# A change to a kernel

A Trainium2 kernel in raw Bass. Each change is traced through the code before it is run; then its result is given, and at the end why.

## The inputs

From the reference program:

~~~python
kernel_name = 'mk_gnn_ffn_d2_gnn_r32_d12b84'
~~~

The reference program's inputs, by name, type and shape:

~~~text
x: float32 [3125, 256]
src: int32 [50000]
dst: int32 [50000]
edge_type_8: int32 [50000]
L0_gnn_weight: float32 [8, 256, 256]
L0_gnn_gamma: float32 [256]
L0_gnn_beta: float32 [256]
L0_ffn_W_fx: float32 [256, 512]
L0_ffn_b_fx: float32 [512]
L0_ffn_W_x: float32 [256, 512]
L0_ffn_b_x: float32 [512]
L0_ffn_W_slice: float32 [64, 64]
L0_ffn_b_slice: float32 [64]
L0_ffn_W_q: float32 [64, 64]
L0_ffn_W_k: float32 [64, 64]
L0_ffn_W_v: float32 [64, 64]
L0_ffn_W_out: float32 [512, 256]
L0_ffn_b_out: float32 [256]
L0_ffn_temperature: float32 [1, 8, 1, 1]
L1_gnn_Wl1: float32 [256, 256]
L1_gnn_bl1: float32 [256]
L1_gnn_Wr1: float32 [256, 256]
L1_gnn_Wl2: float32 [256, 256]
L1_gnn_bl2: float32 [256]
L1_gnn_Wr2: float32 [256, 256]
L1_gnn_Wl3: float32 [256, 256]
L1_gnn_bl3: float32 [256]
L1_gnn_Wr3: float32 [256, 256]
L1_ffn_gate_w: float32 [256, 16]
L1_ffn_gate_b: float32 [16]
L1_ffn_w1: float32 [16, 256, 512]
L1_ffn_b1: float32 [16, 512]
L1_ffn_w2: float32 [16, 512, 256]
L1_ffn_b2: float32 [16, 256]
L1_ffn_gamma: float32 [256]
L1_ffn_beta: float32 [256]
~~~

## The kernel

This version passes the check below. Parts that the changes do not touch are left out, as marked.

~~~python
from contextlib import ExitStack, contextmanager
import concourse.bass as bass
from concourse import mybir
FP32 = mybir.dt.float32
I32 = mybir.dt.int32
U32 = mybir.dt.uint32
ALU = mybir.AluOpType
ACT = mybir.ActivationFunctionType
AX = mybir.AxisListType.X
P = 128
D = 256
KD = D // P
N = 3125
T = -(-N // P)
LAST = N - (T - 1) * P
NP = T * P
E = 50000
R = 8
EC = -(-E // P)
EK = -(-EC // P)
EP, EF = 125, 400
RING = 16
GROUP = RING // 2
PAIRS = -(-(EC + T - 1) // RING) * RING
ROUNDS = PAIRS // RING
HEADS, HD = 8, 64
INNER = HEADS * HD
HP = INNER // P
SCALE = HD ** -0.5
LAYERS = 3
# ... lines 31 to 33 left out
ETILES = (N * TOPK + X16 * (P - 1)) // P
EPS = 1e-5
NOWHERE = -1.0e6
class Chain:
    def __init__(self, eng, sem):
        self.eng, self.sem, self.n, self.shift = eng, sem, 0, 0
# ... lines 40 to 48 left out
    def loop(self, start, end, per):
        before, at = self.shift, self.n
        with self.eng.Fori(start, end) as i:
            self.shift = (i - start) * per + before
            yield i
            assert self.n - at == per, (self.n - at, per)
        self.shift, self.n = before, at + per * (end - start)
def node_tiles(eng, body, chain=None, per=0):
    body(0, 0, 0)
    body(1, 0, 1)
    loop = chain.loop(1, T // 2, 2 * per) if chain else eng.Fori(1, T // 2)
    with loop as i:
        body(2 * i, i, 0)
        body(2 * i + 1, i, 1)
    body(T - 1, T // 2, 0)
def first_use(t):
    return isinstance(t, int) and t < 2
def gnn_ffn_moe_program(nc, A, out):
    ctx = ExitStack()
    sems = {}
    def sem(name):
        if name not in sems:
            sems[name] = ctx.enter_context(nc.semaphore(name))
        return sems[name]
    def sb(name, shape, dt=FP32):
        return ctx.enter_context(nc.sbuf_tensor(name, shape, dt))
    with ctx:
        projected = nc.dram_tensor("projected", (NP * R, D), FP32)
        nodes = nc.dram_tensor("nodes", (NP, D), FP32)
# ... lines 78 to 82 left out
        acc = sb("acc", [P, (T + 1) * (D + 1)])
        accv = acc[:, :].rearrange("p (t d) -> p t d", d=D + 1)
        sw = sb("sw", [P, T * INNER])
        swv = sw[:, :].rearrange("p (t d) -> p t d", d=INNER)
        rows = sb("rows", [P, RING, D + 1])
        ident = sb("ident", [P, P])
        before = sb("before", [P, P])
        ones = sb("ones", [P, P])
        inv_n = sb("inv_n", [P, P])
        iota = sb("iota", [P, PAIRS + 2])
        pidx = sb("pidx", [P, EK])
        eps = sb("eps", [P, 1])
        onehot = sb("onehot", [P, 4, P])
        pair_dst = sb("pair_dst", [P, PAIRS + 2])
        pair_row0 = sb("pair_row0", [P, PAIRS], I32)
        pair_row = sb("pair_row", [P, PAIRS], I32)
# ... lines 99 to 104 stand in the diff
        hT = sb("hT", [P, 2, 4, P])
        wide = sb("wide", [P, 8, D])
        gamma_b, beta_b, bout_b, gf_b, bf_b = (wide[:, j, :] for j in range(5))
        bl_b = wide[:, 5:8, :]
        col = sb("col", [P, 4, D])
        w_fx = sb("w_fx", [P, KD, INNER])
        w_out = sb("w_out", [HD, HEADS, D])
        wc = sb("wc", [P, KD, INNER])
        bc = sb("bc", [P, INNER])
        sage_w = sb("sage_w", [P, LAYERS * 4, D])
        gate_w = sb("gate_w", [P, KD, X16])
        smalls = sb("smalls", [P, 640])
        small_i = sb("small_i", [P, 6, 32], I32)
        small_f = sb("small_f", [P, 10, 32])
        flag = sb("flag", [P, 1], I32)
# ... lines 120 to 135 left out
        def carve(tile, start, shape, dt=FP32):
            n = 1
            for s in shape[1:]:
                n *= s
            v = tile[0:shape[0], start:start + n]
            return (v.bitcast(dt) if dt != FP32 else v), start + n
# ... lines 142 to 186 left out
        tnT, a = carve(acc, a, [P, KD * INNER])
        tnT = tnT.rearrange("p (k n) -> p k n", k=KD)
        norm_row, a = carve(acc, a, [1, INNER])
        slice_t, a = carve(acc, a, [HD, INNER])
        q_t, a = carve(acc, a, [HD, INNER])
        k_t, a = carve(acc, a, [HD, INNER])
        v_s, a = carve(acc, a, [HD, INNER])
        attn, a = carve(acc, a, [HD, INNER])
        attn_t, o_t = q_t, k_t
        mid, a = carve(acc, a, [P, HP * D])
        mid = mid.rearrange("p (g d) -> p g d", g=HP)
        b_fx, a = carve(acc, a, [1, INNER])
        odd = wc[0:HD, :, :].rearrange("p k n -> p (k n)").rearrange("p (g d) -> p g d", g=HP)
        assert a <= (T + 1) * (D + 1), a
        sw_stage, a = carve(acc, 0, [P, 2 * INNER])
# ... lines 202 to 215 stand in the diff
        w2 = w2.rearrange("p (s k d) -> p s k d", s=2, k=KF)
        hidden, a = carve(sw, a, [P, 2 * KF * P])
# ... lines 218 to 235 left out
        ent_row, a = carve(sw, a, [P, ENTRIES], I32)
        ent_row2, a = carve(sw, a, [P, ENTRIES], I32)
        ent_tok, a = carve(sw, a, [P, ENTRIES], I32)
# ... lines 239 to 246 left out
        tile_xi, a = carve(sw, a, [P, ETILES], I32)
        slot_tok, a = carve(sw, a, [P, ETILES], I32)
        assert a <= T * INNER, a
        ps = [ctx.enter_context(nc.psum_tensor(f"bank{j}", [P, 512], FP32)) for j in range(8)]
# ... lines 251 to 257 stand in the diff
        @block.sync
        def _(sp):
# ... lines 260 to 308 left out
            table = projected.ap().rearrange("(t p r) d -> t p (r d)", p=P, r=R)
            def store_projected(t, use, slot):
                sp.wait_ge(sem("proj_copied"), t + 1)
                sp.dma_start(table[bass.ds(t, 1), :, :].rearrange("a p n -> p (a n)"), proj[:, slot, :])\
                    .then_inc(sem(f"proj_stored{slot}"), 16)
            node_tiles(sp, store_projected)
# ... lines 315 to 318 left out
            sp.wait_ge(sem("h_ready"), 2 * T)
            sp.dma_start(b_fx, A["L0_ffn_b_fx"].unsqueeze(0)).then_inc(sem("b_fx_in"), 16)
# ... lines 321 to 331 stand in the diff
            sp.dma_start(slots.ap().rearrange("(p c) a -> p (c a)", p=P), slot_tok)\
                .then_inc(sem("slots_cleared"), 16)
            for j in range(RING):
                sp.wait_ge(sem(f"rows_in{j}"), scattered(j))
# ... lines 336 to 338 left out
            def load_expert(c, use, slot):
                e = sp.value_load(tile_xi[0:1, bass.ds(c, 1)], min_val=0, max_val=X16 - 1)
                if not first_use(c):
# ... lines 342 to 372 left out
        def _(pool):
# ... lines 374 to 387 left out
            def stage(t, slot, out_, tile, ready, used):
                if ready:
                    pool.wait_ge(*ready)
                if not first_use(t):
                    pool.wait_ge(*used)
                pool.nop(nofuse=True)
                pool.tensor_copy(out_, tile[:, bass.ds(t, 1), 0:out_.shape[1]].rearrange("p a n -> p (a n)"))\
                    .then_inc(sem("tile_staged"), 1)
            node_tiles(pool, lambda t, use, slot: stage(
                t, slot, h_stage1[:, slot, :], h, (sem("h_ready"), t + 1), (sem("transposed"), t - 1)))
            pool.wait_ge(sem("flag_ready"), 1)
            late = pool.value_load(flag[0:1, 0:1], min_val=0, max_val=E)
            with pool.If(late > 0):
# ... lines 401 to 408 left out
                with pool.Fori(0, EF) as c:
# ... lines 410 to 414 left out
                    pool.indirect_dma_start(out=in_order.ap(), out_offset=bass.IndirectOffsetOnAxis(ap=fone_idx, axis=0),
                                            in_=fone_pay, in_offset=None).then_inc(sem("f_moved"), 16)
# ... lines 417 to 427 left out
            pool.memset(onehot[:, 0, 0:1], 0.0).then_inc(sem("edges_ready"), 1)
            pool.wait_ge(sem("edges_ready"), 1)
# ... lines 430 to 437 stand in the diff
                    pool.nop(nofuse=True)
                    pool.tensor_copy(staged[:, g, :], index[:, bass.ds(t, GROUP)]).then_inc(sem("staged"), 1)
# ... lines 440 to 459 stand in the diff
                pool.wait_ge(sem("sw_ready"), t + 1)
                pool.nop(nofuse=True)
# ... lines 462 to 467 left out
            with pool.Fori(1, T // 2) as i:
# ... lines 469 to 473 left out
            keep_weights(T - 1, 0)
            pool.wait_ge(sem("sw_kept"), T)
# ... lines 476 to 493 stand in the diff
            pool.memset(slot_tok, 0).then_inc(sem("slots_set"), 1)
            pool.wait_ge(sem("toks"), 1)
            pool.wait_ge(sem("places"), 1)
            pool.wait_ge(sem("slots_cleared"), 16)
            def scatter(j0, m, parts, g, before_):
                for k in before_:
                    pool.wait_ge(*k)
                pool.nop(nofuse=True)
                pool.tensor_copy(staged[0:parts, g, 0:m], ent_row[0:parts, bass.ds(j0, m)])\
                    .then_inc(sem("staged"), 1)
                pool.tensor_copy(staged_tok[0:parts, g, 0:m], ent_tok[0:parts, bass.ds(j0, m)])\
                    .then_inc(sem("staged"), 1)
            def send(g, m, parts):
                for k in range(m):
                    pool.indirect_dma_start(
                        out=slots.ap(), out_offset=bass.IndirectOffsetOnAxis(ap=staged[0:parts, g, k:k + 1], axis=0),
                        in_=staged_tok[0:parts, g, k:k + 1], in_offset=None,
                    ).then_inc(sem(f"rows_in{g * GROUP + k}"), 16)
            for g in range(2):
                scatter(g * GROUP, GROUP, P, g, ())
                n += 2
                pool.wait_ge(sem("staged"), n)
                send(g, GROUP, P)
            with pool.Fori(1, 3) as i:
                for g in range(2):
                    scatter(i * RING + g * GROUP, GROUP, P, g,
                            [(sem(f"rows_in{g * GROUP + k}"), 16 * i + edge_rows) for k in range(GROUP)])
                    pool.wait_ge(sem("staged"), (i - 1) * 4 + (n + 2 * g + 2))
                    pool.nop(nofuse=True)
                    send(g, GROUP, P)
            n += 8
            scatter(3 * RING, TOPK, LAST, 0, [(sem(f"rows_in{k}"), edge_rows + 48) for k in range(GROUP)])
            n += 2
# ... lines 527 to 533 stand in the diff
            n += 2 * (ETILES // RING)
            pool.wait_ge(sem("y_stored0"), 16 * (ETILES // 2))
            pool.wait_ge(sem("y_stored1"), 16 * (ETILES // 2))
            pool.wait_ge(sem("x_used"), ETILES)
            gathers(0, expert_rows.ap(), ent_posi, "combined", 0, [n])
            with pool.Fori(1, 3) as i:
                gathers(i, expert_rows.ap(), ent_posi, "combined", 0, [n + i * 2])
            n += 6
            pool.wait_ge(sem("combined"), 2 * RING + GROUP)
            pool.tensor_copy(staged[:, 0, 0:TOPK], ent_posi[:, 3 * RING:3 * RING + TOPK]).then_inc(sem("staged"), 1)
            pool.wait_ge(sem("staged"), n + 1)
            for k in range(TOPK):
                pool.indirect_dma_start(
                    out=rows[:, k, 0:D], out_offset=None, in_=expert_rows.ap(),
                    in_offset=bass.IndirectOffsetOnAxis(ap=staged[:, 0, k:k + 1], axis=0),
                ).then_inc(sem(f"rows_in{k}"), 16)
        @block.scalar
        def _(act):
# ... lines 552 to 556 left out
            def project(t, use, slot):
# ... lines 558 to 560 left out
                act.copy(hT[:, slot, 0:KD, :], ps[slot][:, 0:D].rearrange("p (k n) -> p k n", k=KD))\
                    .then_inc(sem("hT_ready"), 1)
                if not first_use(t):
                    act.wait_ge(sem(f"proj_stored{slot}"), 16 * use)
                for j in range(4):
                    act.wait_ge(sem("p_mm"), t * 4 + (j + 1))
                    ins = act.copy(proj[:, slot, j * 512:(j + 1) * 512], ps[2 + j][:, :])
# ... lines 568 to 571 left out
            node_tiles(act, project)
            for m in range(6):
                act.wait_ge(sem("sage_tp"), m + 1)
                act.copy(sage_w[:, 2 * m:2 * m + 2, :], ps[m % 2][:, :].rearrange("p (k n) -> p k n", k=KD))\
                    .then_inc(sem("sage_done"), 1)
            for k in range(KD):
# ... lines 578 to 583 stand in the diff
            act.activation(col[:, 0, :], ps[5][:, 0:D], ACT.Sqrt, bias=eps[:, 0:1]).then_inc(sem("bn_sd"), 1)
            root(1)
            def scores(t, use, slot):
                act.wait_ge(sem("transposed"), t + (SCORES + 1))
                act.copy(hT[:, slot, 0:KD, :], ps[slot][:, 0:D].rearrange("p (k n) -> p k n", k=KD))\
                    .then_inc(sem("hT_ready"), 1)
                act.wait_ge(sem("l_shifted"), t + 1)
                v = swv[:, bass.ds(t, 1), :].rearrange("p a n -> p (a n)")
                act.activation(v, v, ACT.Exp).then_inc(sem("l_exp"), 1)
            node_tiles(act, scores)
            for k in range(KD):
                act.wait_ge(sem("tn_tp"), k + 1)
                act.copy(tnT[:, k, :], ps[k][:, :]).then_inc(sem("s_evac"), 1)
            act.wait_ge(sem("tn_tp"), 3)
            act.copy(norm_row, ps[2][0:1, :]).then_inc(sem("s_evac"), 1)
            act.wait_ge(sem("st_mm"), 1)
            act.copy(slice_t, ps[3][0:HD, :]).then_inc(sem("s_evac"), 1)
            for j, tile in enumerate((q_t, k_t, v_s)):
                act.wait_ge(sem("qkv_mm"), j + 1)
                act.copy(tile, ps[j][0:HD, :]).then_inc(sem("s_evac"), 1)
            act.wait_ge(sem("attn_shifted"), 1)
            act.activation(attn, attn, ACT.Exp, scale=SCALE).then_inc(sem("attn_exp"), 1)
            act.wait_ge(sem("attn_tp"), 1)
            act.copy(attn_t, ps[4][0:HD, :]).then_inc(sem("s_evac"), 1)
            act.wait_ge(sem("o_mm"), 1)
            act.copy(o_t, ps[5][0:HD, :]).then_inc(sem("s_evac"), 1)
            for g in range(HP):
                act.wait_ge(sem("m_mm"), g + 1)
                act.copy(mid[0:HD, g, :], ps[g][0:HD, 0:D]).then_inc(sem("mid_even"), 1)
                ins = act.copy(odd[:, g, :], ps[g][0:HD, D:2 * D])
# ... lines 614 to 616 left out
            def spread(t, use, slot):
                act.wait_ge(sem("transposed"), t + (SPREAD + 1))
                act.copy(hT[:, slot, :, :], ps[slot][:, :].rearrange("p (k n) -> p k n", k=4))\
# ... lines 620 to 634 stand in the diff
                act.copy(hT[:, slot, 0:KD, :], ps[slot][:, 0:D].rearrange("p (k n) -> p k n", k=KD))\
                    .then_inc(sem("hT_ready"), 1)
            node_tiles(act, gate_tile)
            act.wait_ge(sem("gate_diff"), 1)
            act.activation(gate_t[:, 1, :], gate_t[:, 0, :], ACT.Exp).then_inc(sem("gate_exp"), 1)
            def x_copy(c, slot):
                act.wait_ge(sem("x_used"), c + 1)
                act.copy(hT[:, slot, 0:KD, :], ps[slot][:, 0:D].rearrange("p (k n) -> p k n", k=KD))\
                    .then_inc(sem("hT_ready"), 1)
            def expert_act(c, slot, last=False):
                if not last:
# ... lines 646 to 652 left out
            with act.Fori(0, ETILES // 2 - 1) as i:
# ... lines 654 to 656 left out
            expert_act(ETILES - 1, 1, last=True)
            root(4)
        @block.tensor
        def _(pe):
            pe.wait_ge(sem("ident_ready"), 1)
            pe.wait_ge(sem("const"), 6)
            pe.wait_ge(sem("cum_ready"), 1)
            pe.matmul(ps[6][:, 0:T + 2], ones[0:EP, :], cum, start=True, stop=True).then_inc(sem("tot_mm"), 1)
            pe.matmul(ps[7][:, 0:T + 2], before[0:EP, :], cum, start=True, stop=True).then_inc(sem("tot_mm"), 1)
            def tile_of(v, t):
                return v[:, bass.ds(t, 1), :].rearrange("p a n -> p (a n)")
            def transpose_h(t, slot, stage, phase):
                pe.wait_ge(sem("tile_staged"), t + (phase + 1))
                for k in range(KD):
                    ins = pe.transpose(ps[slot][:, k * P:(k + 1) * P], stage[:, slot, k * P:(k + 1) * P], ident[:, :])
                ins.then_inc(sem("transposed"), 1)
            pe.wait_ge(sem("w_rel_in"), 32)
            def project(t, use, slot):
                if not (isinstance(t, int) and t == T - 1):
                    transpose_h(t + 1, 1 - slot, h_stage1, 0)
                pe.wait_ge(sem("hT_ready"), t + 1)
                for j in range(4):
                    if not (isinstance(t, int) and t == 0):
                        pe.wait_ge(sem("p_evac"), t * 4 + (j - 3))
                    for k in range(KD):
                        ins = pe.matmul(ps[2 + j][:, :], hT[:, slot, k, :], w_rel_mm[:, k, j * 512:(j + 1) * 512],
# ... lines 683 to 685 left out
            node_tiles(pe, project)
# ... lines 687 to 713 left out
            for w in range(2):
                for k in range(EK):
# ... lines 716 to 723 stand in the diff
                        pe.wait_ge(sem("pair_added"), t - 3)
                    pe.wait_ge(sem(f"rows_in{k}"), r * (16 * ROUNDS) + (i * 16 + 16))
                    pe.matmul(ps[4 + k % 4][:, 0:D + 1], onehot[:, k % 4, :], rows[:, k, :],
                              start=True, stop=True).then_inc(sem("pair_done"), 1)
            def gather_edges(r):
                pair_sums(0, r, isinstance(r, int))
                with pe.Fori(1, ROUNDS) as i:
                    pair_sums(i, r, False)
            pe.wait_ge(sem("pair_tables"), 1)
            gather_edges(0)
            pe.wait_ge(sem("pair_added"), PAIRS)
            def column_mean(bank, v, done, last):
                pe.matmul(bank, inv_n[:, :], v[:, 0, 0:D], start=True, stop=False)
                with pe.Fori(1, T - 1) as t:
                    pe.matmul(bank, inv_n[:, :], tile_of(v, t)[:, 0:D], start=False, stop=False)
                pe.matmul(bank, inv_n[0:last, :], v[0:last, T - 1, 0:D], start=False, stop=True)\
                    .then_inc(sem(done), 1)
# ... lines 741 to 752 left out
            def scores(t, use, slot):
                if not (isinstance(t, int) and t == T - 1):
                    transpose_h(t + 1, 1 - slot, h_stage2, SCORES)
                pe.wait_ge(sem("hT_ready"), t + (SCORES + 1))
# ... lines 757 to 823 left out
            def transpose_sw(t, slot):
                pe.wait_ge(sem("tile_staged"), t + (SPREAD + 1))
                for g in range(HP):
                    ins = pe.transpose(ps[slot][:, g * P:(g + 1) * P], sw_stage[:, slot, g * P:(g + 1) * P],
                                       ident[:, :])
                ins.then_inc(sem("transposed"), 1)
            def spread(t, use, slot):
                if not (isinstance(t, int) and t == T - 1):
                    transpose_sw(t + 1, 1 - slot)
                pe.wait_ge(sem("hT_ready"), t + (SPREAD + 1))
                if not first_use(t):
                    pe.wait_ge(sem("o_added"), t - 1)
                for g in range(HP):
                    ins = pe.matmul(ps[4 + slot][:, 0:D], hT[:, slot, g, :], mid[:, g, :],
                                    start=g == 0, stop=g == HP - 1)
# ... lines 839 to 875 stand in the diff
            pe.matmul(ps[6][:, 32:32 + X16], before[:, :], counts, start=True, stop=True)\
                .then_inc(sem("counts_mm"), 1)
            def transpose_tokens(c, use, k16, slot):
                pe.wait_ge(sem(f"rows_in{k16}"), scattered(k16) + 16 + use * 16)
                for k in range(KD):
                    ins = pe.transpose(ps[slot][:, k * P:(k + 1) * P], rows[:, k16, k * P:(k + 1) * P], ident[:, :])
                ins.then_inc(sem("x_used"), 1)
            def expert(c, use, j, last=False):
                slot = j % 2
                pe.wait_ge(sem(f"expert_in{slot}"), use * (64 * RING // 2) + 64 * (j // 2 + 1))
                pe.wait_ge(sem("hT_ready"), c + (EXPERTS + 1))
                for f in range(KF):
                    for k in range(KD):
                        ins = pe.matmul(hid_bank(slot, f), w1[:, slot, k, f * P:(f + 1) * P],
                                        hT[:, slot, k, :], start=k == 0, stop=k == KD - 1)
# ... lines 891 to 907 left out
            use = ETILES // RING - 1
# ... lines 909 to 911 left out
        def _(dve):
            link = Chain(dve, sem("link"))
            dve.wait_ge(sem("const"), 6)
            link(dve.tensor_scalar(before[:, :], iota[:, 0:P], pidx[:, 0:1], None, ALU.is_gt))
            dve.tensor_scalar(ident[:, :], iota[:, 0:P], pidx[:, 0:1], None, ALU.is_equal).then_inc(sem("ident_ready"), 1)
# ... lines 917 to 929 left out
            def normalise(src, dst, k):
# ... lines 931 to 946 left out
                with dve.Fori(0, T) as t:
                    dve.tensor_scalar(dst[:, bass.ds(t, 1), 0:D].rearrange("p a n -> p (a n)"),
                                      src[:, bass.ds(t, 1), 0:D].rearrange("p a n -> p (a n)"),
                                      mv[:, bass.ds(t, 1), 0:1].rearrange("p a n -> p (a n)"),
                                      nrm[:, 2, bass.ds(t, 1)], ALU.subtract, ALU.mult).then_inc(sem("h_ready"), 1)
                dve.wait_ge(sem("h_ready"), (k + 1) * T)
# ... lines 953 to 994 left out
            first, last_, seg = (small_i[:, j, 0:T + 1] for j in range(3))
# ... lines 996 to 1049 left out
            dve.sem_inc(sem("pair_tables"), 1)
            def build_onehot(t, base, k):
                dve.tensor_scalar(onehot[:, k % 4, :], iota[:, 0:P], pair_dst[:, bass.ds(t, 1)], None, ALU.is_equal)\
                    .then_inc(sem("onehot_ready"), 1)
            def add_pairs(i, r, first):
                for k in range(RING):
                    t = i * RING + k
                    g = r * PAIRS + t
                    build_onehot(t + 2, 0, k + 2)
                    b = dve.value_load(pair_tile[0:1, bass.ds(t, 1)], min_val=0, max_val=T)
                    if not (first and k == 0):
                        dve.wait_ge(sem("pair_added"), g)
                    dve.wait_ge(sem("pair_done"), g + 1)
                    v = accv[:, bass.ds(b, 1), :].rearrange("p a n -> p (a n)")
                    dve.tensor_tensor(v, v, ps[4 + k % 4][:, 0:D + 1], ALU.add).then_inc(sem("pair_added"), 1)
            def gather_edges(r):
                link(dve.memset(acc[:, :], 0.0))
                for k in range(2):
                    build_onehot(k, 0, k)
                add_pairs(0, r, isinstance(r, int))
                with dve.Fori(1, ROUNDS) as i:
                    add_pairs(i, r, False)
            gather_edges(0)
            dve.wait_ge(sem("pair_added"), PAIRS)
# ... lines 1074 to 1099 left out
            def weights_tile(t, use, slot):
# ... lines 1101 to 1110 left out
                dve.tensor_tensor(sw_stage[:, slot, :].rearrange("p (a n) -> p a n", a=HEADS), v3,
                                  rs.unsqueeze(2).to_broadcast([P, HEADS, HD]), ALU.mult).then_inc(sem("sw_ready"), 1)
# ... lines 1113 to 1144 left out
            link(dve.tensor_tensor(av, av, rs.unsqueeze(2).to_broadcast([HD, HEADS, HD]), ALU.mult))
            dve.sem_inc(sem("attn_ready"), 1)
            def add_spread(t, use, slot):
# ... lines 1148 to 1150 left out
            node_tiles(dve, add_spread)
            dve.wait_ge(sem("o_added"), T)
# ... lines 1153 to 1206 stand in the diff
                                   gb_b.unsqueeze(1).to_broadcast([P, T, X16]), ALU.add))
            for t in range(T):
# ... lines 1209 to 1216 left out
            link.mark(dve.tensor_scalar(hs[:, 8:9], pidx[:, 0:1], float(LAST), 99.0, ALU.is_ge, ALU.mult))
            link(dve.tensor_copy(ent3, at8[:, :, 0:TOPK]))
            link(dve.tensor_scalar(ent3[:, T - 1, :], ent3[:, T - 1, :], hs[:, 8:9], None, ALU.add))
            with link.loop(0, X16, 1) as e:
# ... lines 1221 to 1256 left out
            def copy_y(c, use, slot):
                dve.wait_ge(sem("y_done"), c + 1)
                if not first_use(c):
                    dve.wait_ge(sem(f"y_stored{slot}"), 16 * use)
# ... lines 1261 to 1266 left out
            def combine(i, n):
                for k in range(n):
# ... lines 1269 to 1272 left out
                    dve.wait_ge(sem(f"rows_in{k}"), scattered(k) + 16 * (ETILES // RING) + (i * 16 + 16))
# ... lines 1274 to 1309 left out
~~~

## The check

Each version is built for the chip and then run in the instruction-level simulator with its race detector on. The run must end, and the outputs must be finite and agree with the reference within bounds. A version can fail by a data race, a semaphore race, a deadlock, NaN or inf, wrong values, a read of memory that it has not written, or a refusal by the build. The simulator fills memory that was never written with NaN and refuses most reads of bytes that still belong to an earlier tile.

## Change 1, to the kernel above

~~~diff
--- before.py
+++ after.py
@@ -99,6 +99,7 @@
         pair_tile = sb("pair_tile", [P, PAIRS], I32)
         staged = sb("staged", [P, 2, GROUP], I32)
         staged_tok = sb("staged_tok", [P, 2, GROUP], I32)
+        pair_index = sb("pair_index", [P, 2, GROUP], I32)
         bst = sb("bst", [P, T, 6])
         mv = sb("mv", [P, T, 2])
         nrm = sb("nrm", [P, 4, T])
@@ -202,14 +203,23 @@
         sw_stage = sw_stage.rearrange("p (s n) -> p s n", s=2)
         h_stage2, a = carve(acc, a, [P, 2 * D])
         h_stage2 = h_stage2.rearrange("p (s d) -> p s d", s=2)
-        stage4, a = carve(sw, 0, [P, 2 * 4 * P])
-        stage4 = stage4.rearrange("p (s n) -> p s n", s=2)
+        h_stage3, a = carve(sw, 0, [P, 2 * D])
+        h_stage3 = h_stage3.rearrange("p (s d) -> p s d", s=2)
         elu_v, a = carve(sw, a, [P, 2 * D])
         elu_v = elu_v.rearrange("p (s d) -> p s d", s=2)
         elu_n, a = carve(sw, a, [P, 2 * D])
         elu_n = elu_n.rearrange("p (s d) -> p s d", s=2)
         elu_e, a = carve(sw, a, [P, 2 * D])
         elu_e = elu_e.rearrange("p (s d) -> p s d", s=2)
+        elu_p, a = carve(sw, a, [P, 2 * D])
+        elu_p = elu_p.rearrange("p (s d) -> p s d", s=2)
+        layers_end = a
+        z_out, a = carve(sw, a, [P, 2 * D])
+        z_out = z_out.rearrange("p (s d) -> p s d", s=2)
+        root_part, a = carve(sw, a, [P, T * D])
+        root_part = root_part.rearrange("p (t d) -> p t d", t=T)
+        assert a <= T * INNER, a
+        a = layers_end
         w1, a = carve(sw, a, [P, 2 * KD * FF])
         w1 = w1.rearrange("p (s k f) -> p s k f", s=2, k=KD)
         w2, a = carve(sw, a, [P, 2 * KF * D])
@@ -251,7 +261,7 @@
         edge_rows = 16 * ROUNDS * (LAYERS + 1)
         def scattered(k):
             return edge_rows + 16 * (ENTRIES // RING + (1 if k < ENTRIES % RING else 0))
-        SCORES, SPREAD, SAGE, GATE, EXPERTS = T, 2 * T, 3 * T, 6 * T, 7 * T
+        SCORES, SPREAD, TABLE, GATE, EXPERTS = T, 2 * T, 3 * T, 6 * T, 7 * T
         def hid_bank(slot, f):
             return ps[(2 if slot == 0 else 6) + f // 2][:, f % 2 * P:(f % 2 + 1) * P]
         block = ctx.enter_context(nc.Block())
@@ -321,11 +331,14 @@
             sp.wait_ge(sem("odd_heads"), 1)
             sp.dma_start(mid[HD:P, :, :], odd).then_inc(sem("mid_moved"), 16)
             nodes_v = nodes.ap().rearrange("(t p) d -> p t d", p=P)
-            sp.wait_ge(sem("h_ready"), 3 * T)
-            sp.dma_start(nodes_v, h[:, :, 0:D]).then_inc(sem("nodes_stored"), 16)
-            with sp.Fori(0, LAYERS - 1) as layer:
-                sp.wait_ge(sem("layer_out"), layer * T + T)
-                sp.dma_start(nodes_v, h[:, :, 0:D]).then_inc(sem("nodes_stored"), 16)
+            def store_tables(layer):
+                def store(t, use, slot):
+                    sp.wait_ge(sem("z_copied"), t + layer * T + 1)
+                    sp.dma_start(nodes.ap()[bass.ds(t * P, P), :], z_out[:, slot, :])\
+                        .then_inc(sem(f"z_stored{slot}"), 16)
+                node_tiles(sp, store)
+            with sp.Fori(0, LAYERS) as layer:
+                store_tables(layer)
             sp.wait_ge(sem("h_ready"), 4 * T)
             sp.dma_start(nodes_v, h[:, :, 0:D]).then_inc(sem("nodes_stored"), 16)
             sp.wait_ge(sem("slots_set"), 1)
@@ -430,8 +443,15 @@
             pool.wait_ge(sem("sage_done"), 6)
             pool.memset(rows[:, :, D:D + 1], 1.0).then_inc(sem("rows_ones"), 1)
             pool.wait_ge(sem("rows_ones"), 1)
-            def gathers(i, table, index, done, base, count, groups=(0, 1)):
-                for g in groups:
+            def gather_group(g, table, indices):
+                for k in range(GROUP):
+                    slot = g * GROUP + k
+                    pool.indirect_dma_start(
+                        out=rows[:, slot, 0:D], out_offset=None, in_=table,
+                        in_offset=bass.IndirectOffsetOnAxis(ap=indices[:, g, k:k + 1], axis=0),
+                    ).then_inc(sem(f"rows_in{slot}"), 16)
+            def gathers(i, table, index, done, base, count):
+                for g in range(2):
                     t = i * RING + g * GROUP
                     if not (isinstance(i, int) and i == 0):
                         pool.wait_ge(sem(done), base + t + (GROUP - RING))
@@ -440,20 +460,17 @@
                     count[0] = count[0] + 1
                     pool.wait_ge(sem("staged"), count[0])
                     pool.nop(nofuse=True)
-                    for k in range(GROUP):
-                        slot = g * GROUP + k
-                        pool.indirect_dma_start(
-                            out=rows[:, slot, 0:D], out_offset=None, in_=table,
-                            in_offset=bass.IndirectOffsetOnAxis(ap=staged[:, g, k:k + 1], axis=0),
-                        ).then_inc(sem(f"rows_in{slot}"), 16)
-            def gather_edges(r, table, index):
-                gathers(0, table, index, "pair_done", r * PAIRS, [r * 2 * ROUNDS])
-                with pool.Fori(1, ROUNDS) as i:
-                    gathers(i, table, index, "pair_done", r * PAIRS, [r * 2 * ROUNDS + i * 2])
+                    gather_group(g, table, staged)
+            def gather_edges(r, table):
+                with pool.Fori(0, ROUNDS) as i:
+                    for g in range(2):
+                        pool.wait_ge(sem("index_staged"), i * 2 + (r * 2 * ROUNDS + g + 1))
+                        pool.nop(nofuse=True)
+                        gather_group(g, table, pair_index)
             pool.wait_ge(sem("pair_tables"), 1)
             pool.wait_ge(sem("proj_stored0"), 16 * (T // 2 + 1))
             pool.wait_ge(sem("proj_stored1"), 16 * (T // 2))
-            gather_edges(0, projected.ap(), pair_row0)
+            gather_edges(0, projected.ap())
             def stage_scores(t, slot):
                 stage(t, slot, h_stage2[:, slot, :], h, (sem("h_ready"), t + (T + 1)), (sem("transposed"), t + (SCORES - 1)))
             def keep_weights(t, slot):
@@ -476,18 +493,31 @@
             pool.wait_ge(sem("m_mm"), HP)
             node_tiles(pool, lambda t, use, slot: stage(
                 t, slot, sw_stage[:, slot, :], swv, None, (sem("transposed"), t + (SPREAD - 1))))
-            with pool.Fori(1, LAYERS + 1) as r:
-                pool.wait_ge(sem("nodes_stored"), 16 * r)
+            node_tiles(pool, lambda t, use, slot: stage(
+                t, slot, h_stage3[:, slot, :], h, (sem("h_ready"), t + (2 * T + 1)), (sem("transposed"), t + (TABLE - 1))))
+            def layer_tiles(layer):
+                def layer_tile(t, use, slot):
+                    n = layer * T
+                    pool.wait_ge(sem("elu_in"), t + n + 1)
+                    if not first_use(t):
+                        pool.wait_ge(sem("h_staged"), t + n - 1)
+                    pool.nop(nofuse=True)
+                    pool.tensor_scalar(elu_p[:, slot], elu_v[:, slot], 0.0, None, ALU.max)\
+                        .then_inc(sem("elu_pos"), 1)
+                    pool.wait_ge(sem("h_staged"), t + n + 1)
+                    pool.nop(nofuse=True)
+                    pool.tensor_copy(h[:, bass.ds(t, 1), 0:D].rearrange("p a n -> p (a n)"), h_stage3[:, slot, :])\
+                        .then_inc(sem("layer_out"), 1)
+                node_tiles(pool, layer_tile)
+            with pool.Fori(0, LAYERS) as layer:
+                for slot in range(2):
+                    pool.wait_ge(sem(f"z_stored{slot}"), (layer + 1) * (16 * ((T + 1 - slot) // 2)))
                 pool.nop(nofuse=True)
-                gather_edges(r, nodes.ap(), pair_row)
-                b = (r - 1) * T
-                def stage_layer(t, use, slot):
-                    pool.wait_ge(sem("pair_added"), r * PAIRS + PAIRS)
-                    stage(t, slot, stage4[:, slot, D:2 * D], h, None, (sem("transposed"), b + (t + (SAGE - 1))))
-                node_tiles(pool, stage_layer)
-            n = 2 * ROUNDS * (LAYERS + 1)
+                gather_edges(layer + 1, nodes.ap())
+                layer_tiles(layer)
+            n = 0
             node_tiles(pool, lambda t, use, slot: stage(
-                t, slot, stage4[:, slot, 0:D], h, (sem("h_ready"), t + (3 * T + 1)), (sem("transposed"), t + (GATE - 1))))
+                t, slot, h_stage3[:, slot, :], h, (sem("h_ready"), t + (3 * T + 1)), (sem("transposed"), t + (GATE - 1))))
             pool.wait_ge(sem("layers_done"), 1)
             pool.iota(ent_tok.rearrange("p (t k) -> p t k", k=TOPK), [[P, T], [0, TOPK]], base=0,
                       channel_multiplier=1).then_inc(sem("toks"), 1)
@@ -527,7 +557,7 @@
             pool.wait_ge(sem("staged"), n)
             send(0, TOPK, LAST)
             pool.wait_ge(sem("slot_tok_in"), 16)
-            pool.wait_ge(sem("nodes_stored"), 16 * (LAYERS + 1))
+            pool.wait_ge(sem("nodes_stored"), 16)
             gathers(0, nodes.ap(), slot_tok, "x_used", 0, [n])
             with pool.Fori(1, ETILES // RING) as i:
                 gathers(i, nodes.ap(), slot_tok, "x_used", 0, [n + i * 2])
@@ -578,6 +608,17 @@
                 act.wait_ge(sem("wx_tp"), k + 1)
                 act.copy(w_xT[:, :, k * P:(k + 1) * P], ps[2 + k][:, :].rearrange("p (g n) -> p g n", g=HP))\
                     .then_inc(sem("wxT_ready"), 1)
+            def stage_indices(i, r, index):
+                for g in range(2):
+                    if not (isinstance(i, int) and i == 0 and r is None):
+                        act.wait_ge(sem("pair_done"), i * RING + ((0 if r is None else r * PAIRS) + g * GROUP + GROUP - RING))
+                    act.nop(nofuse=True)
+                    act.copy(pair_index[:, g, :], index[:, bass.ds(i * RING + g * GROUP, GROUP)])\
+                        .then_inc(sem("index_staged"), 1)
+            act.wait_ge(sem("pair_tables"), 1)
+            stage_indices(0, None, pair_row0)
+            with act.Fori(1, ROUNDS) as i:
+                stage_indices(i, None, pair_row0)
             act.wait_ge(sem("centred"), 1)
             act.activation(squares, accv[:, 0:T, 0:D], ACT.Square).then_inc(sem("squared"), 1)
             act.wait_ge(sem("bn_var"), 1)
@@ -620,15 +661,65 @@
                     .then_inc(sem("hT_ready"), 1)
             node_tiles(act, spread)
             root(2)
-            with act.Fori(0, LAYERS) as layer:
-                b = layer * T
-                def layer_tile(t, use, slot):
-                    act.wait_ge(sem("transposed"), b + (t + (SAGE + 1)))
-                    act.copy(hT[:, slot, :, :], ps[slot][:, :].rearrange("p (k n) -> p k n", k=4))\
-                        .then_inc(sem("hT_ready"), 1)
-                    act.wait_ge(sem("elu_neg"), b + (t + 1))
-                    act.activation(elu_e[:, slot], elu_n[:, slot], ACT.Exp).then_inc(sem("elu_exp"), 1)
-                node_tiles(act, layer_tile)
+            def table_tile(t, layer, slot):
+                act.wait_ge(sem("transposed"), t + layer * T + (TABLE + 1))
+                act.copy(hT[:, slot, 0:KD, :], ps[slot][:, 0:D].rearrange("p (k n) -> p k n", k=KD))\
+                    .then_inc(sem("hT_ready"), 1)
+            def table_out(t, layer, use, slot):
+                act.wait_ge(sem("z_mm"), t + layer * T + 1)
+                stores = (T + 1 - slot) // 2
+                if not (first_use(t) and isinstance(layer, int) and layer == 0):
+                    act.wait_ge(sem(f"z_stored{slot}"), (layer * stores + use) * 16)
+                act.nop(nofuse=True)
+                act.copy(z_out[:, slot, :], ps[6 + slot][:, 0:D]).then_inc(sem("z_copied"), 1)
+            def first_table(t, use, slot):
+                table_tile(t, 0, slot)
+                table_out(t, 0, use, slot)
+            node_tiles(act, first_table)
+            def root_copies(i, layer):
+                act.wait_ge(sem("root_tp"), layer * T + (i + 1))
+                act.copy(hT[:, 0, 0:KD, :], ps[0][:, 0:D].rearrange("p (k n) -> p k n", k=KD))\
+                    .then_inc(sem("root_hT"), 1)
+            def root_stage(i, layer):
+                act.nop(nofuse=True)
+                act.copy(h_stage3[:, 0, :], h[:, bass.ds(i, 1), 0:D].rearrange("p a n -> p (a n)"))\
+                    .then_inc(sem("root_staged"), 1)
+            def gather_layer(layer):
+                stage_indices(0, layer + 1, pair_row)
+                root_stage(0, layer)
+                root_copies(0, layer)
+                root_stage(1, layer)
+                with act.Fori(1, T - 1) as i:
+                    stage_indices(i, layer + 1, pair_row)
+                    root_copies(i, layer)
+                    root_stage(i + 1, layer)
+                stage_indices(T - 1, layer + 1, pair_row)
+                root_copies(T - 1, layer)
+                for i in range(T, ROUNDS):
+                    stage_indices(i, layer + 1, pair_row)
+            def layer_exp(t, layer, slot):
+                act.wait_ge(sem("elu_neg"), t + layer * T + 1)
+                act.activation(elu_e[:, slot], elu_n[:, slot], ACT.Exp).then_inc(sem("elu_exp"), 1)
+            with act.Fori(0, LAYERS - 1) as layer:
+                gather_layer(layer)
+                layer_exp(0, layer, 0)
+                layer_exp(1, layer, 1)
+                table_tile(0, layer + 1, 0)
+                with act.Fori(0, T // 2 - 1) as i:
+                    layer_exp(2 * i + 2, layer, 0)
+                    table_tile(2 * i + 1, layer + 1, 1)
+                    table_out(2 * i, layer + 1, i, 0)
+                    layer_exp(2 * i + 3, layer, 1)
+                    table_tile(2 * i + 2, layer + 1, 0)
+                    table_out(2 * i + 1, layer + 1, i, 1)
+                layer_exp(T - 1, layer, 0)
+                table_tile(T - 2, layer + 1, 1)
+                table_out(T - 3, layer + 1, T // 2 - 1, 0)
+                table_tile(T - 1, layer + 1, 0)
+                table_out(T - 2, layer + 1, T // 2 - 1, 1)
+                table_out(T - 1, layer + 1, T // 2, 0)
+            gather_layer(LAYERS - 1)
+            node_tiles(act, lambda t, use, slot: layer_exp(t, LAYERS - 1, slot))
             root(3)
             def gate_tile(t, use, slot):
                 act.wait_ge(sem("transposed"), t + (GATE + 1))
@@ -716,8 +807,8 @@
                     ins = pe.matmul(ps[6 + w][:, 0:PAIRS], edges_v[:, k, :, w], chosen_v[:, k, :],
                                     start=k == 0, stop=k == EK - 1)
                 ins.then_inc(sem("pairs_mm"), 1)
-            def pair_sums(i, r, first):
-                for k in range(RING):
+            def pair_sums(i, r, first, ks=range(RING)):
+                for k in ks:
                     t = r * PAIRS + (i * RING + k)
                     pe.wait_ge(sem("onehot_ready"), r * (PAIRS + 2) + (i * RING + k + 1))
                     if not (first and k < 4):
@@ -839,37 +930,65 @@
                 ins.then_inc(sem("spread_mm"), 1)
             transpose_sw(0, 0)
             node_tiles(pe, spread)
-            with pe.Fori(1, LAYERS + 1) as r:
-                gather_edges(r)
-                b = (r - 1) * T
-                def transposes(t, slot):
-                    pe.wait_ge(sem("agg_ready"), b + (t + 1))
-                    pe.wait_ge(sem("tile_staged"), b + (t + (SAGE + 1)))
-                    for q in range(4):
-                        ins = pe.transpose(ps[slot][:, q * P:(q + 1) * P], stage4[:, slot, q * P:(q + 1) * P],
-                                           ident[:, :])
-                    ins.then_inc(sem("transposed"), 1)
-                def layer_tile(t, use, slot):
+            def w_sage(layer, q):
+                return sage_w[:, bass.ds(layer * 4 + q, 1), :].rearrange("p a d -> p (a d)")
+            def table_tile(t, layer, slot):
+                pe.wait_ge(sem("hT_ready"), t + layer * T + (TABLE + 1))
+                if not (first_use(t) and isinstance(layer, int) and layer == 0):
+                    pe.wait_ge(sem("z_copied"), t + layer * T - 1)
+                for k in range(KD):
+                    ins = pe.matmul(ps[6 + slot][:, 0:D], hT[:, slot, k, :], w_sage(layer, k),
+                                    start=k == 0, stop=k == KD - 1)
+                ins.then_inc(sem("z_mm"), 1)
+            transpose_h(0, 0, h_stage3, TABLE)
+            def first_table(t, use, slot):
+                if not (isinstance(t, int) and t == T - 1):
+                    transpose_h(t + 1, 1 - slot, h_stage3, TABLE)
+                table_tile(t, 0, slot)
+            node_tiles(pe, first_table)
+            def root_tile(i, layer, first):
+                pe.wait_ge(sem("root_staged"), layer * T + (i + 1))
+                for k in range(KD):
+                    ins = pe.transpose(ps[0][:, k * P:(k + 1) * P], h_stage3[:, 0, k * P:(k + 1) * P], ident[:, :])
+                ins.then_inc(sem("root_tp"), 1)
+                pair_sums(i, layer + 1, first, range(0, GROUP))
+                pe.wait_ge(sem("root_hT"), layer * T + (i + 1))
+                if not (isinstance(i, int) and i == 0 and first):
+                    pe.wait_ge(sem("root_kept"), layer * T + i)
+                for k in range(KD):
+                    ins = pe.matmul(ps[2][:, 0:D], hT[:, 0, k, :], w_sage(layer, KD + k),
+                                    start=k == 0, stop=k == KD - 1)
+                ins.then_inc(sem("root_mm"), 1)
+                pair_sums(i, layer + 1, first, range(GROUP, RING))
+            def gather_layer(layer):
+                root_tile(0, layer, False)
+                with pe.Fori(1, T) as i:
+                    root_tile(i, layer, False)
+                for i in range(T, ROUNDS):
+                    pair_sums(i, layer + 1, False)
+            def transpose_out(t, layer, slot):
+                pe.wait_ge(sem("h_staged"), t + layer * T + 1)
+                for k in range(KD):
+                    ins = pe.transpose(ps[slot][:, k * P:(k + 1) * P], h_stage3[:, slot, k * P:(k + 1) * P], ident[:, :])
+                ins.then_inc(sem("transposed"), 1)
+            with pe.Fori(0, LAYERS - 1) as layer:
+                gather_layer(layer)
+                transpose_out(0, layer, 0)
+                def next_table(t, use, slot):
                     if not (isinstance(t, int) and t == T - 1):
-                        transposes(t + 1, 1 - slot)
-                    pe.wait_ge(sem("hT_ready"), b + (t + (SAGE + 1)))
-                    if not first_use(t):
-                        pe.wait_ge(sem("elu_read"), b + (t - 1))
-                    for q in range(4):
-                        w = sage_w[:, bass.ds((r - 1) * 4 + q, 1), :].rearrange("p a d -> p (a d)")
-                        ins = pe.matmul(ps[2 + slot][:, 0:D], hT[:, slot, q, :], w, start=q == 0, stop=q == 3)
-                    ins.then_inc(sem("g_mm"), 1)
-                transposes(0, 0)
-                node_tiles(pe, layer_tile)
+                        transpose_out(t + 1, layer, 1 - slot)
+                    table_tile(t, layer + 1, slot)
+                node_tiles(pe, next_table)
+            gather_layer(LAYERS - 1)
             def gate_tile(t, use, slot):
                 if not (isinstance(t, int) and t == T - 1):
-                    transpose_h(t + 1, 1 - slot, stage4, GATE)
+                    transpose_h(t + 1, 1 - slot, h_stage3, GATE)
                 pe.wait_ge(sem("hT_ready"), t + (GATE + 1))
                 for k in range(KD):
                     ins = pe.matmul(ps[7][:, bass.ds(t * X16, X16)], hT[:, slot, k, :], gate_w[:, k, :],
                                     start=k == 0, stop=k == KD - 1)
                 ins.then_inc(sem("gate_mm"), 1)
-            transpose_h(0, 0, stage4, GATE)
+            transpose_h(0, 0, h_stage3, GATE)
             node_tiles(pe, gate_tile)
             pe.wait_ge(sem("counts_ready"), 1)
             pe.matmul(ps[6][:, 0:X16], ones[:, :], counts, start=True, stop=True).then_inc(sem("counts_mm"), 1)
@@ -1153,54 +1272,69 @@
             link(dve.tensor_tensor(x[:, :, :], x[:, :, :], bout_b.unsqueeze(1).to_broadcast([P, T, D]), ALU.add))
             normalise(x, h, 2)
             rdeg = nrm[:, 2, :]
-            with link.loop(1, LAYERS + 1, 3) as r:
-                gather_edges(r)
-                dve.wait_ge(sem("pair_added"), r * PAIRS + PAIRS)
-                b = (r - 1) * T
+            def gather_layer(layer, bl):
+                def keep_root(i):
+                    dve.wait_ge(sem("root_mm"), layer * T + (i + 1))
+                    dve.tensor_tensor(root_part[:, bass.ds(i, 1), :].rearrange("p a n -> p (a n)"), ps[2][:, 0:D],
+                                      bl, ALU.add).then_inc(sem("root_kept"), 1)
+                link(dve.memset(acc[:, :], 0.0))
+                for k in range(2):
+                    build_onehot(k, 0, k)
+                add_pairs(0, layer + 1, False)
+                keep_root(0)
+                with dve.Fori(1, T) as i:
+                    add_pairs(i, layer + 1, False)
+                    keep_root(i)
+                for i in range(T, ROUNDS):
+                    add_pairs(i, layer + 1, False)
+            def elu_in(t, layer, slot):
+                n = layer * T
+                if not first_use(t):
+                    dve.wait_ge(sem("elu_pos"), t + n - 1)
+                dve.scalar_tensor_tensor(elu_v[:, slot], accv[:, bass.ds(t, 1), 0:D].rearrange("p a n -> p (a n)"),
+                                         rdeg[:, bass.ds(t, 1)],
+                                         root_part[:, bass.ds(t, 1), :].rearrange("p a n -> p (a n)"),
+                                         ALU.mult, ALU.add).then_inc(sem("elu_in"), 1)
+                dve.wait_ge(sem("elu_in"), t + n + 1)
+                if not first_use(t):
+                    dve.wait_ge(sem("elu_exp"), t + n - 1)
+                dve.nop(nofuse=True)
+                dve.tensor_scalar(elu_n[:, slot], elu_v[:, slot], 0.0, None, ALU.min).then_inc(sem("elu_neg"), 1)
+            def elu_out(t, layer, slot, last):
+                n = layer * T
+                dve.wait_ge(sem("elu_exp"), t + n + 1)
+                dve.wait_ge(sem("elu_pos"), t + n + 1)
+                if not first_use(t):
+                    dve.wait_ge(sem("layer_out"), t + n - 1)
+                    if not last:
+                        dve.wait_ge(sem("transposed"), t + (layer + 1) * T + (TABLE - 1))
+                dve.nop(nofuse=True)
+                dve.scalar_tensor_tensor(h_stage3[:, slot], elu_e[:, slot], -1.0, elu_p[:, slot], ALU.add, ALU.add)\
+                    .then_inc(sem("h_staged"), 1)
+            def layer_tiles(layer, last):
+                dve.wait_ge(sem("pair_added"), layer * PAIRS + 2 * PAIRS)
+                dve.wait_ge(sem("root_kept"), layer * T + T)
                 link(dve.tensor_scalar(rdeg, accv[:, 0:T, D], 1.0, None, ALU.max))
                 link(dve.reciprocal(rdeg, rdeg))
-                def aggregate(t, slot):
-                    if not first_use(t):
-                        dve.wait_ge(sem("transposed"), b + (t + (SAGE - 1)))
-                    dve.tensor_scalar(stage4[:, slot, 0:D], accv[:, bass.ds(t, 1), 0:D].rearrange("p a n -> p (a n)"),
-                                      rdeg[:, bass.ds(t, 1)], None, ALU.mult).then_inc(sem("agg_ready"), 1)
-                def elu_in(t, use, slot):
-                    dve.wait_ge(sem("g_mm"), b + (t + 1))
-                    if not first_use(t):
-                        dve.wait_ge(sem("layer_out"), b + (t - 1))
-                    dve.tensor_tensor(elu_v[:, slot], ps[2 + slot][:, 0:D],
-                                      bl_b[:, bass.ds(r - 1, 1), :].rearrange("p a n -> p (a n)"), ALU.add)\
-                        .then_inc(sem("elu_read"), 1)
-                    dve.wait_ge(sem("elu_read"), b + (t + 1))
-                    dve.tensor_scalar(elu_n[:, slot], elu_v[:, slot], 0.0, None, ALU.min)\
-                        .then_inc(sem("elu_neg"), 1)
-                def elu_out(t, use, slot):
-                    dve.wait_ge(sem("elu_exp"), b + (t + 1))
-                    dve.scalar_tensor_tensor(elu_v[:, slot], elu_v[:, slot], 0.0, elu_e[:, slot], ALU.max, ALU.add)\
-                        .then_inc(sem("elu_sum"), 1)
-                    dve.wait_ge(sem("elu_sum"), b + (t + 1))
-                    dve.tensor_scalar(h[:, bass.ds(t, 1), 0:D].rearrange("p a n -> p (a n)"), elu_v[:, slot],
-                                      -1.0, None, ALU.add).then_inc(sem("layer_out"), 1)
-                aggregate(0, 0)
-                aggregate(1, 1)
-                elu_in(0, 0, 0)
-                with dve.Fori(0, T // 2 - 1) as i:
-                    aggregate(2 * i + 2, 0)
-                    elu_in(2 * i + 1, i, 1)
-                    elu_out(2 * i, i, 0)
-                    aggregate(2 * i + 3, 1)
-                    elu_in(2 * i + 2, i, 0)
-                    elu_out(2 * i + 1, i, 1)
-                aggregate(T - 1, 0)
-                elu_in(T - 2, 0, 1)
-                elu_out(T - 3, 0, 0)
-                elu_in(T - 1, 0, 0)
-                elu_out(T - 2, 0, 1)
-                elu_out(T - 1, 0, 0)
+                elu_in(0, layer, 0)
+                elu_in(1, layer, 1)
+                elu_out(0, layer, 0, last)
+                elu_in(2, layer, 0)
+                elu_out(1, layer, 1, last)
+                with dve.Fori(1, T // 2) as i:
+                    elu_in(2 * i + 1, layer, 1)
+                    elu_out(2 * i, layer, 0, last)
+                    elu_in(2 * i + 2, layer, 0)
+                    elu_out(2 * i + 1, layer, 1, last)
+                elu_out(T - 1, layer, 0, last)
+            with link.loop(0, LAYERS - 1, 3) as layer:
+                gather_layer(layer, bl_b[:, bass.ds(layer, 1), :].rearrange("p a n -> p (a n)"))
+                layer_tiles(layer, False)
+            gather_layer(LAYERS - 1, bl_b[:, LAYERS - 1, :])
+            layer_tiles(LAYERS - 1, True)
             dve.wait_ge(sem("layer_out"), LAYERS * T)
             link(dve.tensor_tensor(x[:, :, :], x[:, :, :], h[:, :, 0:D], ALU.add))
             dve.sem_inc(sem("layers_done"), 1)
-            dve.wait_ge(sem("nodes_stored"), 16 * LAYERS)
             normalise(x, h, 3)
             dve.wait_ge(sem("gate_mm"), T)
             link(dve.tensor_tensor(logits, ps[7][:, 0:T * X16].rearrange("p (t e) -> p t e", t=T),
~~~

### Trace

1. Hunks in order.
- New SBUF tile `pair_index` [128,2,8] I32, 64 bytes per partition.
- `sw` carves: `stage4` goes; `h_stage3`, `elu_p`, `z_out`, `root_part` come.
- Constant `SAGE` becomes `TABLE`, both 3*T.
- SP: `z_out` tiles are stored to `nodes` under `z_stored0/1`, replacing three whole-table stores.
- Pool: gathers split; `pair_index` is waited for through `index_staged`; a table staging pass; `layer_tiles`; `n = 0`; `nodes_stored` reaches only 16.
- Act: `stage_indices`, `table_tile/table_out`, `root_stage/root_copies`, `layer_exp`.
- PE: table matmuls in banks 6 and 7, root in banks 0 and 2, `transpose_out`, and the gate from `h_stage3`.
- DVE: `keep_root`, new `elu_in/elu_out`, with `link.loop(0, LAYERS - 1, 3)`.

2. Sizes. T=25, PAIRS=416, ROUNDS=26, sw=25*512=12800 floats. `h_stage3` is 0..512, then elu_v, elu_n, elu_e, elu_p end at 2560. `z_out` ends at 3072 and `root_part` (6400) at 9472, so the assert holds. The old end was 1024+3*512=2560, so `w1` keeps its place.

3. Indices. Is `pair_index` overwritten while a gather reads it? Act at i=1, g=0 waits `pair_done` ≥ 16+0+8-16=8. Those eight matmuls waited for `rows_in0..7`, hence for the DMAs that read the indices. The same wait protects the rows slots, because Pool waits `index_staged`. At layer 0, r=1, i=0: 408 and 416, met by the first gather. Trips 0, 1..23, 24 and 25 make 26 rounds. Values stay below NP*R=25600, so they would be exact even in FP32. Closed.

4. Root path. Act: stage(0), copies(0), stage(1), then loop i=1..23 with stage(i+1), then copies(24). PE waits `root_staged`, transposes into bank 0, sums eight pairs, waits `root_hT`, and writes bank 2 after `root_kept` ≥ layer*25+i. DVE increments `root_kept` after round i. Bank 0 is rewritten only after `root_staged` i+2, which Act emits behind `root_copies(i)`. No cycle appears here, and pair sums use banks 4 to 7 only.

5. Table stores. Slot 0 has 13 stores per layer and slot 1 has 12. Act's `(layer * stores + use) * 16` and Pool's `(layer + 1) * (16 * ((T + 1 - slot) // 2))` agree. Pair sums reuse banks 6 and 7 only after rows gathered after `z_stored`, hence after `z_copied`. Closed.

6. ELU. `elu_in(t)` waits `elu_pos` ≥ t+n-1 before rewriting `elu_v`, and `elu_exp` ≥ t+n-1 before rewriting `elu_n`. `elu_p` waits `h_staged` ≥ t+n-1. `elu_out(t)` waits `layer_out` and `transposed` ≥ t+n+74 (n=25*layer with TABLE+T in the sum gives t+(layer+1)*25+74). The last term is written `t + (layer + 1) * T + (TABLE - 1)`. `link` per trip is memset, max, reciprocal = 3. The interleave in Act (`layer_exp(2i+2)`, `table_tile(2i+1)`, `table_out(2i)`) moves: for t=2, PE needs `z_copied` 1, which Act gives after `table_tile(2)`. Closed.

7. Who still reads `h_stage3` when the next layer begins? Pool's `layer_tile` does:
`pool.wait_ge(sem("h_staged"), t + n + 1)` then `pool.tensor_copy(h[...], h_stage3[:, slot, :]).then_inc(sem("layer_out"), 1)`.
Act's `root_stage(0, layer)` writes it: `act.copy(h_stage3[:, 0, :], h[:, bass.ds(i, 1), 0:D]...)`, with no wait but a nop.
Take the end of layer 0 and tile 24, slot 0. DVE `elu_out(24)` has waited `layer_out` ≥ 23 and `elu_pos` ≥ 25, then raises `h_staged` to 25. From there two branches run. Pool copies `h_stage3[:, 0]` into h tile 24 and raises `layer_out` to 25. PE transposes the same slot, Act copies it (`table_tile(24)`), PE multiplies, and Act does `table_out(24)`.
Act then enters layer 1: `stage_indices(0, 2, pair_row)` waits `pair_done` ≥ 824 and 832, both already reached by layer 0's gather. `root_stage(0, 1)` then overwrites `h_stage3[:, 0]`.
Does any wait on that path come after Pool's tile 24 copy? `transposed`, `z_mm`, `z_stored0` ≥ (13+12)*16 and `pair_done` derive from DVE's `h_staged` 25, from PE and from older stores. The `z_stored0` wait covers the store of tile 22, not tile 24, and passes through SP and Act only. DVE's latest knowledge of Pool is `elu_pos` 25, which precedes the copy in Pool's stream. No Act instruction waits `layer_out`. So Pool's read and Act's write of one slot are unordered: a data race, at the first layer boundary. The engines are independent and synchronise only through semaphores, as the Trainium skill's architecture page states. The Pool copy has time to spare in practice, yet nothing orders it.

8. Related read: `root_stage(23)` and `root_stage(24)` read h tiles that Pool wrote. Tiles 0..22 are covered by `layer_out` ≥ 23 and tile 23 by `elu_pos` 25; tile 24 only comes behind this layer's `pair_done`, whose gathers Pool issues after `layer_tiles` without waiting for its own copy. This is weaker, but step 7 does not need it.

9. Counters at the gate. `transpose_h` is untouched: `pe.wait_ge(sem("tile_staged"), t + (phase + 1))`. Which stagings raise `tile_staged`? Project, scores, spread and table give 100. The layers now raise `h_staged` and `layer_out` instead; the removed `stage_layer` had given 75. With `GATE` = 6*T = 150, PE's `transpose_h(0, 0, h_stage3, GATE)` needs `tile_staged` ≥ 151. Pool reaches 102 and then, at t=2, waits `transposed` ≥ 2+149=151, while `transposed` stands at 25*6=150. Neither moves. A left-out extra increment is excluded, because the earlier version's 6T total is already accounted for by its stagings: project, scores, spread and the removed 75. This is a certain hang, after all three layers.

10. Staged count. `staged` is no longer raised by edge gathers, so `n = 0` fits. Scatter and expert gathers then count from zero. Closed.

11. Ranking. Two faults stand. The unordered pair on `h_stage3[:, 0]` arises between layers 0 and 1, and it lies on every schedule as a missing order. The hang on `tile_staged` is certain too but lies after layer 2. With the race detector on during the run, the race should be met first; the hang would be the result if the detector lets it go by.

Verdict before the run: it fails with a data race (chance of passing: 2 in 100).

### Result

The version failed with a data race.

~~~text
RaceCondition: Single-core race (core 0)
WRITE(sw) without proper synchronization with prior op READ(sw) which is Pool instruction #1027, but this WRITE is only synchronized with Pool instructions through #1026.
Prior Instruction I-897 :  PL TensorCopy out=[dt.float32@h_now_set+6168:[[6425, 128], [1, 256]]] in=[dt.float32@sw_set:[[12800, 128], [1, 256]]]  update:S[layer_out]++1
Current Instruction I-1783 : ACT TensorCopy out=[dt.float32@sw_set:[[12800, 128], [1, 256]]] in=[dt.float32@h_now_set:[[6425, 128], [1, 256]]]  update:S[root_staged]++1
~~~

## Trying a fix

Step 7 found it: the `root_staged` copy, I-1783, overwrites `h_stage3[:, 0]`, read by Pool's `layer_out` copy, I-897 (#1027); ordering stops at #1026. Act needs the previous layer's `layer_out` total. Step 9's gate count is also mended: 4*T stagings precede it.

~~~diff
--- before.py
+++ after.py
@@ -687,4 +687,5 @@
             def gather_layer(layer):
                 stage_indices(0, layer + 1, pair_row)
+                act.wait_ge(sem("layer_out"), layer * T)
                 root_stage(0, layer)
                 root_copies(0, layer)
@@ -983,5 +984,5 @@
             def gate_tile(t, use, slot):
                 if not (isinstance(t, int) and t == T - 1):
-                    transpose_h(t + 1, 1 - slot, h_stage3, GATE)
+                    transpose_h(t + 1, 1 - slot, h_stage3, TABLE + T)
                 pe.wait_ge(sem("hT_ready"), t + (GATE + 1))
                 for k in range(KD):
@@ -989,5 +990,5 @@
                                     start=k == 0, stop=k == KD - 1)
                 ins.then_inc(sem("gate_mm"), 1)
-            transpose_h(0, 0, h_stage3, GATE)
+            transpose_h(0, 0, h_stage3, TABLE + T)
             node_tiles(pe, gate_tile)
             pe.wait_ge(sem("counts_ready"), 1)
~~~

The wait asks for 0, 25 and 50, so every earlier copy by Pool ends before Act reuses the slot or reads `h`. Those copies need nothing that Act does later, so no cycle forms. PE's gate waits then start at `tile_staged` 101, while `hT_ready` and `transposed` rightly keep 150 as base. The remaining risk is an overlap of the enlarged `sw` carves with left-out lines, or another hidden count; a pass is more likely than not. Chance of passing: 77 in 100.

The patched version passed the check.

The run confirms that the patched version meets no race, hang or bound failure; it was not run on a chip. The `layer_out` wait cures the race. It costs the overlap of root staging in layers 1 and 2 with Pool's last copies, which is the order that the shared slot needs. The `TABLE + T` hunks were never run alone, so the pass fits step 9's count of 100 earlier stagings but does not prove the hang. The check asks for no other mending.

## Why change 1 failed

A slot may be refilled once all readers of its last contents are done, and the refill has to be ordered after each of those reads. The message states the missing order, and the Trainium skill's architecture page gives the rule: engines run in parallel and semaphores alone order them. Before the change, no printed line of Act wrote a slot of `stage4`, and DVE wrote `h` straight from `elu_v`, so this pair did not exist. A chip could put tile 0's values in tile 24 of `h` if Pool ran late (not run).

The trace in hindsight. Step 7 decided it, and the forecast before the first run was right. The message names the pair but not the layer; the first boundary, 0 to 1, is likely.

Step 6 has two false details. "waits `layer_out` and `transposed` ≥ t+n+74" should be t+n+99 for `transposed`, since 25 + 74 = 99, and t+n-1 for `layer_out`. "which Act gives after `table_tile(2)`" is wrong: `table_out(0)` stands before `table_tile(2)`. Its conclusion survives.

Step 9's hang recounts: `tile_staged` 100 before the gate against a wait for 151. It was not run by itself; the patched version removes it with `TABLE + T`, waiting for 101.

Step 7's "No Act instruction waits `layer_out`" covers printed lines only; the message supports it. "has time to spare in practice" was a guess.

To carry over. When a change lets another engine refill a staging slot, list every reader of the slot's last contents and check that the refill is ordered after each one, above all at the boundary between loop trips.
